# A change to a kernel

A Trainium2 kernel in raw Bass. Each change is traced through the code before it is run; then its result is given, and at the end why.

## The inputs

The reference program's inputs, by name, type and shape:

~~~text
x: float32 [8, 128, 512]
itok_B_1_7: int32 [8]
itok_Bx16_0_63: int32 [8, 16]
itok_B_207_1644: int32 [8]
L0_cond_weight: float32 [512, 512]
L0_cond_bias: float32 [512]
L0_cond_lora_a_weights: float32 [8, 16, 512]
L0_cond_lora_b_weights: float32 [8, 512, 16]
L0_cond_scaling_factors: float32 [8]
L0_attn_w_qkv: float32 [768, 512]
L0_attn_b_qkv: float32 [768]
L0_attn_w_dense: float32 [512, 512]
L0_attn_b_dense: float32 [512]
L0_cond2_Wq: float32 [4096, 512]
L0_cond2_Wk: float32 [1024, 512]
L0_cond2_Wv: float32 [1024, 512]
L0_cond2_Wo: float32 [512, 4096]
L0_cond2_q_norm_w: float32 [128]
L0_cond2_k_norm_w: float32 [128]
L0_cond2_k_cache: float32 [64, 32, 8, 128]
L0_cond2_v_cache: float32 [64, 32, 8, 128]
L0_ffn_W: float32 [512, 512]
L0_ffn_b: float32 [512]
L0_ffn_A: float32 [64, 512]
L0_ffn_B: float32 [512, 64]
L0_ffn_gate_w: float32 [4, 512]
L0_ffn_gate_b: float32 [4]
~~~

## The kernel

This version passes the check below. Parts that the changes do not touch are left out, as marked.

~~~python
from contextlib import ExitStack
import numpy as np
import concourse.bass as bass
from concourse import mybir
ALU = mybir.AluOpType
ACT = mybir.ActivationFunctionType
AX = mybir.AxisListType
F32 = mybir.dt.float32
F32R = mybir.dt.float32r
BF16 = mybir.dt.bfloat16
I32 = mybir.dt.int32
P = 128
B, S, D = 8, 128, 512
KT = D // P
H1, G1, D1 = 32, 8, 16
R1 = 16
C1 = 8
QKV1 = (H1 + 2 * G1) * D1
G, REP, HD = 8, 4, 128
PAGES, PSIZE, NPP = 64, 32, 16
L = PSIZE * NPP
LT = L // P
NT = LT + 1
QKV2 = (REP + 2) * HD
# ... lines 25 to 30 stand in the diff
MAXR, NR = 64, 4
W3 = D + NR + MAXR
# ... lines 33 to 40 left out
def over(ap, n):
    return ap.unsqueeze(1).broadcast_to([ap.shape[0], n, ap.shape[1]])
# ... lines 43 to 94 stand in the diff
        low_ps, low_sb, yt_ps, yt_sb = sem("low_ps"), sem("low_sb"), sem("yt_ps"), sem("yt_sb")
        q_ps, kv_ps, qkv_sb = sem("q_ps"), sem("kv_ps"), sem("qkv_sb")
        rope_ab, rope_done, v_sb = sem("rope_ab"), sem("rope_done"), sem("v_sb")
        qt_ps, kt_ps, qt_sb, bd_sb = sem("qt_ps"), sem("kt_ps"), sem("qt_sb"), sem("bd_sb")
        sc_ps, masked, bias_sb, exp_done = sem("sc_ps"), sem("masked"), sem("bias_sb"), sem("exp_done")
# ... lines 100 to 102 left out
        de_ps, xb_sb, x1_sb, x1_out = sem("de_ps"), sem("xb_sb"), sem("x1_sb"), sem("x1_out")
        xt_ps, xh_sb, xl_sb = sem("xt_ps"), sem("xh_sb"), sem("xl_sb")
        def slots(slot):
            for b in range(-2, B + 1):
# ... lines 107 to 120 stand in the diff
            def load_in(b):
                wait(sp, xb_sb, b)
                sp.dma_start(xin[:], t["x"][bass.ds(b, 1)].rearrange("b s d -> (b s) d")).then_inc(xin_in, 16)
# ... lines 124 to 129 stand in the diff
                    sp.dma_start(dst[:], t[name]).then_inc(signal, 16)
            for c in range(KT):
                sp.dma_start(raw[:, c], t["w2"][0, c]).then_inc(raw_in[c], 16)
            sp.wait_ge(ids_in, 16)
# ... lines 134 to 139 stand in the diff
                    load(b + 2)
                if b > -2:
                    for n in range((b + 1) * EARLY, min(b + 2, B + 1) * EARLY):
# ... lines 143 to 152 stand in the diff
                pe.wait_ge(xt_in, 16 * (a + 1))
                wait(pe, xl_sb, a - 2)
# ... lines 155 to 157 left out
            def cond(a):
                pe.wait_ge(low_sb, a + 1)
                wait(pe, qt_sb, a)
# ... lines 161 to 166 left out
            def project_q(a):
# ... lines 168 to 170 left out
                wait(pe, bd_sb, KT * a)
# ... lines 172 to 174 left out
            def project_kv(a):
# ... lines 176 to 185 left out
            def turn_q(a):
# ... lines 187 to 190 left out
            def scores(b, c):
                if c == 0:
                    pe.wait_ge(qt_sb, b + 1)
                if c % 2 == 0:
                    pe.wait_ge(bd_sb, KT * b + c // 2 + 1)
                wait(pe, masked, 8 * b + c - 1)
# ... lines 197 to 205 left out
            def context(b, half):
# ... lines 207 to 209 left out
                for odd in range(2):
                    pe.wait_ge(pt_sb[odd], 4 * b + 2 * (half + 1))
# ... lines 212 to 216 left out
            def dense(d):
# ... lines 218 to 222 left out
                wait(pe, xl_sb, d)
                for k in range(KT):
                    mm = pe.matmul(ps[:, M0, :], cxt[:, k], wd[:, k], start=k == 0, stop=k == KT - 1)
                mm.then_inc(de_ps, 1)
            def turn_x1(d):
                pe.wait_ge(x1_sb, d + 1)
# ... lines 229 to 251 stand in the diff
                    turn_probs(b, 1)
                    turn_probs(b, 2)
                if inside(b - 1):
                    dense(b - 1)
                if inside(b):
                    scores(b, 7)
                    turn_probs(b, 3)
                if inside(b + 1):
                    turn_k(b + 1)
                if inside(b):
# ... lines 262 to 271 stand in the diff
                if inside(b + 2):
                    low_rank(b + 2)
                if inside(b):
# ... lines 275 to 282 stand in the diff
                act.wait_ge(low_ps, a + 1)
                wait(act, yt_ps, a)
                act.activation(low[:], ps[:, M0, 0:P], ACT.Copy, scale=chosen[:, a:a + 1]).then_inc(low_sb, 1)
# ... lines 286 to 294 left out
            def qt_out(a):
                act.wait_ge(qt_ps, a + 1)
                wait(act, sc_ps, 8 * a)
                act.activation(qt[:].rearrange("p k s -> p (k s)"), ps[:, M1, :], ACT.Copy).then_inc(qt_sb, 1)
# ... lines 299 to 306 left out
            def probs_out(b, c):
                act.wait_ge(pt_ps, 8 * b + c + 1)
                wait(act, pv_done, 2 * b + c // 4 - 1)
                act.activation(pt[:, c].rearrange("p j s -> p (j s)"), ps[:, PT[c % 2], :], ACT.Copy).then_inc(pt_sb[1], 1)
            def context_out(d):
                act.wait_ge(pv_done, 2 * (d + 1))
                wait(act, de_ps, d)
                act.activation(cxt[:].rearrange("p k s -> p (k s)"), ps[:, CTX, :], ACT.Copy).then_inc(cxt_sb, 1)
# ... lines 315 to 325 stand in the diff
                    exponent(b, 3)
                    exponent(b, 4)
                if inside(b - 1):
# ... lines 329 to 335 stand in the diff
                    table_sines(act)
                if inside(b + 1):
                    qt_out(b + 1)
                if inside(b - 1):
# ... lines 340 to 358 stand in the diff
                dve.wait_ge(id_sb, 1)
                dve.tensor_scalar(chosen[:], adapter_f[:], which[:, 0:1], ls[:, 0:1], ALU.is_equal, ALU.mult).then_inc(chosen_sb, 1)
            def kv_out(a):
# ... lines 362 to 364 left out
                dve.tensor_tensor(qkv[:, D:], ps[:, M1, 0:QKV1 - D], b_qkv[:, D:], ALU.add).then_inc(qkv_sb, 1)
            def q_out(a):
# ... lines 367 to 371 left out
                dve.tensor_tensor(qkv[:, 0:D], ps[:, M2, :], b_qkv[:, 0:D], ALU.add).then_inc(qkv_sb, 1)
# ... lines 373 to 381 left out
            def keys_out(a, parts):
# ... lines 383 to 386 left out
                for k in parts:
                    dve.tensor_tensor(bd[:, k], over(ps[:, M2, k * P:(k + 1) * P], 8), wide(blocks[:], P), ALU.mult).then_inc(bd_sb, 1)
            def mask(b, c):
# ... lines 390 to 396 left out
                op.then_inc(masked, 1)
                dve.wait_ge(masked, 8 * b + c + 1)
                dve.tensor_scalar(nb[:, 4 * c:4 * c + 4], mx[:, 4 * c:4 * c + 4], -1.0 / D1, None, ALU.mult).then_inc(bias_sb, 1)
            def probs_out(b, c):
                dve.wait_ge(pt_ps, 8 * b + c + 1)
                wait(dve, pv_done, 2 * b + c // 4 - 1)
                dve.tensor_copy(pt[:, c].rearrange("p j s -> p (j s)"), ps[:, PT[c % 2], :]).then_inc(pt_sb[0], 1)
# ... lines 404 to 407 left out
            def residual(d):
# ... lines 409 to 411 left out
                wait(dve, x1_out, 16 * (d - 1))
                dve.tensor_tensor(x1[:, d % 2], ps[:, M0, :], xb[:, d % 2], ALU.add).then_inc(x1_sb, 1)
            def x1_rest(d):
# ... lines 415 to 423 stand in the diff
                    invert(b, 1)
# ... lines 425 to 433 left out
                if inside(b):
                    mask(b, 5)
# ... lines 436 to 447 stand in the diff
                    mask(b, 7)
# ... lines 449 to 453 left out
                if b == 0:
# ... lines 455 to 462 stand in the diff
                    mask(b + 1, 1)
# ... lines 464 to 471 stand in the diff
                qk = qkv[:, 0:NQK * D1].rearrange("p (h d) -> p h d", d=D1)
                half = D1 // 2
                pool.tensor_tensor(rope_a[:], qk, over(cos[:], NQK), ALU.mult)
                pool.tensor_tensor(rope_b[:, :, 0:half], qk[:, :, half:], over(sin[:, 0:half], NQK), ALU.mult)
                pool.tensor_tensor(rope_b[:, :, half:], qk[:, :, 0:half], over(sin[:, half:], NQK), ALU.mult).then_inc(rope_ab, 1)
            def values(a):
                pool.wait_ge(qkv_sb, 2 * (a + 1))
                wait(pool, pv_done, 2 * a)
                half = G1 // 2
                rows = qkv[:, NQK * D1:].rearrange("p (g d) -> p g d", d=D1)
# ... lines 482 to 484 left out
            def normalize(b, c):
                pool.wait_ge(ri_sb, 8 * b + c + 1)
                pool.tensor_tensor(pr[:, c % 4], pr[:, c % 4], wide(ri[:, 4 * c:4 * c + 4], P), ALU.mult).then_inc(pn_sb, 1)
            def with_bias(b):
                if b == 0:
                    pool.wait_ge(rest_in, 16 * len(rest))
# ... lines 491 to 518 stand in the diff
    key_row = sb("key_row", [P, NT * P])
    token = sb("token", [P, 1])
    inv = sb("inv", [P, HD // 2])
    norms = sb("norms", [P, 2, HD])
    pos = sb("pos", [P, B])
    angle = sb("angle", [P, B, HD // 2])
    turns = sb("turns", [P, B, HD // 2])
# ... lines 526 to 531 left out
    def load_tables(act):
# ... lines 533 to 539 left out
    def table_angles(dve):
# ... lines 541 to 551 left out
    def table_products(dve):
# ... lines 553 to 564 left out
    def table_sines(act):
# ... lines 566 to 569 left out
def phase2_consts(nc, ctx):
    sb = lambda n, s, d: ctx.enter_context(nc.sbuf_tensor(n, s, d))
    return (sb("mask_row", [P, B, NT * P], BF16),
            sb("cw", [P, B, 2, HD], F32), sb("sw", [P, B, 2, HD], F32))
class Item:
    def __init__(self, g, b):
        self.g, self.b = (g, b) if b < B else (g + 1, b - B)
        self.n = self.g * B + self.b
    def ahead(self, k):
        return Item(self.g, self.b + k)
    def before(self):
        if isinstance(self.n, int) and self.n == 0:
            return None
# ... lines 583 to 589 stand in the diff
    NX = NR + MAXR
# ... lines 591 to 599 left out
    x1 = [old[b // 4][:, b % 4 * D:(b % 4 + 1) * D] for b in range(B)]
# ... lines 601 to 604 left out
    first = sb("first", [P, NR])
# ... lines 606 to 624 left out
    def load(sp):
        sp.wait_ge(wql_sb, KT * (G + 1))
        sp.wait_ge(wkvl_sb, G + 1)
        sp.dma_start(bt, t["bt"]).then_inc(weights_in, 16)
# ... lines 629 to 634 stand in the diff
        for b in range(B):
            sp.wait_ge(y_sb, b + 1)
            sp.dma_start(out[b], hacc[:, b]).then_inc(stored, 16)
        sp.wait_ge(stored, 16 * B)
    def turn(pe, b):
        wait(pe, htl_sb, b - 1)
        pe.wait_ge(h_sb, DONE - B + b + 1)
# ... lines 642 to 651 left out
    def gate(pe, b):
# ... lines 653 to 659 left out
        if b == 2:
            pe.wait_ge(ol_sb, DONE)
            pe.wait_ge(h_sb, DONE)
        wait(pe, y_sb, b - 2)
        product(pe, b, gate_of(b), slice(D, W3), True).then_inc(gl_ps, 1)
    def rest(pe, b):
        product(pe, b, rows_of(b), slice(0, D), False).then_inc(f_ps, 1)
    def low_rank(pe, b):
        pe.wait_ge(low_sb, b + 1)
        pe.transpose(lowt_of(b), flat(low[:, b % 2]), ident[:]).then_inc(lowt_ps, 1)
# ... lines 670 to 736 left out
    def low_rest(dve, b):
        dve.wait_ge(lowth_sb, b + 1)
        half = slice(MAXR, 2 * MAXR)
        dve.tensor_tensor(lowt[half, b % 2], lowt_of(b)[half], lowt[half, b % 2], ALU.subtract).then_inc(lowtl_sb, 1)
    def finish(dve, b):
        dve.wait_ge(done_ps, b + 1)
        dve.wait_ge(xb_sb, b + 1)
        dve.tensor_tensor(hacc[:, b], rows_of(b), hacc[:, b], ALU.add).then_inc(y_sb, 1)
# ... lines 745 to 757 left out
    def prepare(pool):
# ... lines 759 to 761 left out
        for b in range(B):
            pool.wait_ge(ht_ps, b + 1)
# ... lines 764 to 798 stand in the diff
        woh_sb, wol_sb = sem("woh_sb"), sem("wol_sb")
# ... lines 800 to 808 left out
        oh_sb, ol_sb, h_sb = sem("oh_sb"), sem("ol_sb"), sem("h_sb")
        flat_ps = ps[:].rearrange("p a b -> p (a b)")
# ... lines 811 to 819 stand in the diff
                    one, two = m.ahead(1), m.ahead(2)
                    slot(m, one if one.exists() else None, two if two.exists() else None, m.before())
# ... lines 822 to 827 left out
        def kv_width(g):
# ... lines 829 to 835 stand in the diff
        def _(sp):
            def chunk(g, c):
                if c < KT:
                    wait(sp, wol_sb, KT * (g - 1) + c + 1)
                else:
                    wait(sp, wql_sb, KT * (g + 1))
                    wait(sp, wkvl_sb, g + 1)
                if isinstance(g, int) and g == G:
                    src = t["w3"][c:c + 1]
                else:
                    src = t["w2"][bass.ds(g, 1), c] if c < KT else t["wo2"][bass.ds(g, 1), c - KT]
                sp.dma_start(raw[:, c % KT, 0:src.shape[-1]], src.rearrange("g p n -> (g p) n")).then_inc(raw_in[c % KT], 16)
            def rows(m):
                wait(sp, kcl_sb, m.n)
                keys = kv_dram[m.b, m.g, :, 0:HD * PSIZE].rearrange("j (d s) -> d j s", d=HD)
                sp.dma_start(ck[:].rearrange("p (j s) -> p j s", s=PSIZE), keys).then_inc(ck_in, 16)
                wait(sp, vcl_sb, m.n)
                for q in range(LT):
                    rows_of = kv_dram[m.b, m.g, :, HD * PSIZE:].rearrange("(t q) (s d) -> q s t d", q=LT, d=HD)[q]
                    sp.dma_start(cv[q * PSIZE:(q + 1) * PSIZE], rows_of).then_inc(cv_in, 16)
            def slot(m, one, two, last):
                if two and two.g == 0 and two.b == 6:
# ... lines 858 to 866 stand in the diff
                        chunk(m.g + 1, c)
# ... lines 868 to 877 stand in the diff
            store(sp)
        @block.tensor
        def _(pe):
            def three(out, lhs, rhs, start=True, stop=True):
                pe.matmul(out, lhs[0], rhs[0], start=start, stop=False)
# ... lines 883 to 888 stand in the diff
                    mm = three(ps[:, bank, 0:cols.stop - cols.start], (x1t_h[:, m.b, k], x1t_l[:, m.b, k]),
                               (w_h[:, k, cols], w_l[:, k, cols]), k == 0, k == KT - 1)
                mm.then_inc(done, 1)
            def project_q(m):
                wait(pe, qtl_sb, m.n)
                project(m, PJQ, slice(0, REP * HD), q_ps)
            def project_kv(m):
# ... lines 896 to 899 left out
            def turn_q(m):
# ... lines 901 to 904 left out
            def turn_new(m):
                pe.wait_ge(kr_sb, m.n + 1)
                pe.transpose(ps[:, PJK, 0:P], ka[:], ident[:]).then_inc(kn_ps, 1)
            def scores(m, h):
# ... lines 909 to 934 left out
            def values_of_lows(m):
                pe.wait_ge(pl_sb, REP * (m.n + 1))
                for h, l, i in value_pairs(m):
# ... lines 938 to 943 stand in the diff
                for h in range(REP):
                    tile = slice(h * P, (h + 1) * P)
                    pe.matmul(ps[:, SM, :], o_h[:, tile], wo_h[:, h], start=h == 0, stop=False)
                    pe.matmul(ps[:, SM, :], o_h[:, tile], wo_l[:, h], start=False, stop=False)
# ... lines 948 to 952 left out
            def slot(m, one, two, last):
                if last:
                    turn_probs(last, 3)
                if one:
                    turn_q(one)
                if m:
                    scores(m, 1)
                if last:
                    values_of_highs(last)
                    values_of_lows(last)
                if m:
                    scores(m, 2)
                    turn_probs(m, 0)
                if two:
                    project_q(two)
                if m:
                    turn_probs(m, 1)
                if one:
                    turn_new(one)
                if m:
                    scores(m, 3)
                if last:
                    out_of_highs(last)
                if m:
                    turn_probs(m, 2)
                if one:
                    scores(one, 0)
                if last:
# ... lines 981 to 987 stand in the diff
            turn_probs(end, 3)
# ... lines 989 to 996 left out
        def _(act):
            def q_weights(g):
                wait(act, q_ps, B * g)
                for c in range(KT):
                    act.wait_ge(raw_in[c], 16 * (2 * g + 1))
                    act.activation(w_h[:, c, 0:D], raw[:, c, 0:D], ACT.Copy).then_inc(wqh_sb, 1)
            def kv_weights(g):
                wait(act, k_ps, B * g)
                cols = slice(D, D + kv_width(g))
                act.activation(w_h[:, :, cols], raw[:, :, cols], ACT.Copy).then_inc(wkvh_sb, 1)
            def out_weights(g, c):
                act.wait_ge(raw_in[c], 16 * (2 * g + 2))
                wait(act, wo_ps, B * g)
                act.activation(wo_h[:, c], raw[:, c, 0:D], ACT.Copy).then_inc(woh_sb, 1)
            def squares(m):
# ... lines 1012 to 1016 left out
            def new_kv(m):
                act.wait_ge(k_ps, m.n + 1)
                wait(act, rstd_sb, m.n)
                act.activation(squares_out[:, REP], ps[:, PJK, 0:HD], ACT.Square, accum_out=ss[:, REP:REP + 1]).then_inc(ksq_sb, 1)
                wait(act, pv_ps, m.n - 3)
                act.activation(vn_h[:, m.b % 4], ps[:, PJK, HD:2 * HD], ACT.Copy).then_inc(vnh_sb, 1)
            def queries(m):
# ... lines 1024 to 1026 left out
            def cache_keys(m):
# ... lines 1028 to 1030 left out
            def new_keys(m):
                act.wait_ge(kn_ps, m.n + 1)
                act.activation(kt_h[:, m.b % 2, L:], ps[:, PJK, 0:P], ACT.Copy).then_inc(knh_sb, 1)
            def cache_values(m):
# ... lines 1035 to 1037 left out
            def exponent(m, h):
                act.wait_ge(nb_sb, REP * m.n + h + 1)
                wait(act, pt_ps, REP * m.n + h - 1)
                act.activation(pf[:, h % 2], sm[:, h % 2], ACT.Exp, bias=nb[:, m.b % 2, h:h + 1],
                               scale=rstd[:, m.b % 4, h:h + 1], accum_out=rs[:, m.b % 2, h:h + 1]).then_inc(exp_sb, 1)
# ... lines 1043 to 1050 left out
            def slot(m, one, two, last):
                if one:
                    new_kv(one)
                if last:
                    high(last, 3)
                if one:
                    queries(one)
                if m and m.b == 6:
                    kv_weights(m.g + 1)
                if m and m.b == 1:
                    out_weights(m.g, 0)
                    out_weights(m.g, 1)
                if m:
                    exponent(m, 0)
                    exponent(m, 1)
                if m and m.b == 1:
                    out_weights(m.g, 2)
                    out_weights(m.g, 3)
                if one:
                    cache_values(one)
                if last:
                    output(last)
                if m:
                    high(m, 0)
                if one:
                    cache_keys(one)
                if m:
                    exponent(m, 2)
                    high(m, 1)
                if one:
                    new_keys(one)
                if two:
                    squares(two)
                if m:
                    high(m, 2)
# ... lines 1086 to 1093 stand in the diff
            h_out(act, 1)
# ... lines 1095 to 1098 left out
        @block.vector
        def _(dve):
            def rope_products(m):
# ... lines 1102 to 1107 left out
            def new_values(m):
                dve.wait_ge(vnh_sb, m.n + 1)
                dve.tensor_tensor(vn_l[:, m.b % 4], ps[:, PJK, HD:2 * HD], vn_h[:, m.b % 4], ALU.subtract).then_inc(vnl_sb, 1)
# ... lines 1111 to 1114 left out
                dve.tensor_tensor(kb[:].rearrange("p (t d) -> p t d", t=2), turned,
                                  sw[:, m.b, 1].rearrange("p (t d) -> p t d", t=2), ALU.mult).then_inc(kab_sb, 1)
            def queries(m):
                dve.wait_ge(qth_sb, m.n + 1)
                dve.tensor_tensor(qt_l[:, m.b % 2], ps[:, PJQ, :], qt_h[:, m.b % 2], ALU.subtract).then_inc(qtl_sb, 1)
            def new_keys(m):
                dve.wait_ge(knh_sb, m.n + 1)
                dve.tensor_tensor(kt_l[:, m.b % 2, L:], ps[:, PJK, 0:P], kt_h[:, m.b % 2, L:], ALU.subtract).then_inc(knl_sb, 1)
            def maxima(m, h):
# ... lines 1124 to 1129 left out
            def bias(m, h):
# ... lines 1131 to 1133 left out
                dve.scalar_tensor_tensor(out=nb[:, k, h:h + 1], in0=mx[:, k, h:h + 1], scalar=-1.0,
                                         in1=rstd[:, m.b % 4, h:h + 1], op0=ALU.mult, op1=ALU.mult).then_inc(nb_sb, 1)
# ... lines 1136 to 1146 left out
            def output(m):
                dve.wait_ge(oh_sb, m.n + 1)
# ... lines 1149 to 1154 stand in the diff
                    low(last, 3)
                if m:
                    bias(m, 0)
                    maxima(m, 1)
                if one:
                    new_values(one)
                if m:
                    invert(m, 0)
                    bias(m, 1)
                if one:
                    queries(one)
                if m:
                    invert(m, 1)
                    maxima(m, 2)
                    bias(m, 2)
                    low(m, 0)
                if m:
                    invert(m, 2)
                if last:
                    output(last)
                if m:
                    low(m, 1)
                if one:
                    new_keys(one)
                if m:
                    maxima(m, 3)
                    bias(m, 3)
                if two:
                    rope_products(two)
                if m:
                    low(m, 2)
                    invert(m, 3)
                if one:
# ... lines 1188 to 1195 stand in the diff
            low(end, 3)
            h_rest(dve, 1)
# ... lines 1198 to 1203 left out
        def _(pool):
            def q_weights(g, cs):
                for c in cs:
                    pool.wait_ge(wqh_sb, KT * g + c + 1)
                    pool.tensor_tensor(w_l[:, c, 0:D], raw[:, c, 0:D], w_h[:, c, 0:D], ALU.subtract).then_inc(wql_sb, 1)
            def kv_weights(g):
                pool.wait_ge(wkvh_sb, g + 1)
                cols = slice(D, D + kv_width(g))
                pool.tensor_tensor(w_l[:, :, cols], raw[:, :, cols], w_h[:, :, cols], ALU.subtract).then_inc(wkvl_sb, 1)
            def out_weights(g, c):
                pool.wait_ge(woh_sb, KT * g + c + 1)
                pool.tensor_tensor(wo_l[:, c], raw[:, c, 0:D], wo_h[:, c], ALU.subtract).then_inc(wol_sb, 1)
            def rms(m):
# ... lines 1217 to 1220 left out
                pool.tensor_scalar(r, ss[:], 1.0 / HD, EPS, ALU.mult, ALU.add).then_inc(ms_sb, 1)
                pool.wait_ge(ms_sb, m.n + 1)
                pool.tensor_tensor(r, r, half[:], ALU.pow).then_inc(rstd_sb, 1)
            def rope_queries(m):
                pool.wait_ge(qab_sb, m.n + 1)
                pool.tensor_tensor(ra[:], ra[:], rb[:], ALU.add).then_inc(qr_sb, 1)
            def rope_keys(m):
# ... lines 1228 to 1232 left out
                pool.tensor_scalar(ka[:], ka[:], rstd[:, m.b % 4, REP:REP + 1], None, ALU.mult).then_inc(kr_sb, 1)
            def cache_values(m):
                pool.wait_ge(vch_sb, m.n + 1)
                pool.tensor_tensor(v_l[:, m.b % 2], cv[:], v_h[:, m.b % 2], ALU.subtract).then_inc(vcl_sb, 1)
            def cache_keys(m):
                pool.wait_ge(kch_sb, m.n + 1)
                pool.tensor_tensor(kt_l[:, m.b % 2, 0:L], ck[:], kt_h[:, m.b % 2, 0:L], ALU.subtract).then_inc(kcl_sb, 1)
            def slot(m, one, two, last):
                if m and m.b == 1:
                    out_weights(m.g, 0)
                if one:
                    rms(one)
                if m and m.b == 1:
                    out_weights(m.g, 1)
                if one:
                    rope_keys(one)
                if m and m.b == 1:
                    out_weights(m.g, 2)
                    out_weights(m.g, 3)
                if one:
                    cache_keys(one)
                    cache_values(one)
                if m and m.b == 6:
                    kv_weights(m.g + 1)
                if two:
                    rope_queries(two)
# ... lines 1259 to 1267 stand in the diff
    x1_dram = nc.dram_tensor("x1", [B, S, D], F32).ap()
    kv_dram = nc.dram_tensor("kv_of_batch", [B, G, NPP, 2 * HD * PSIZE], F32).ap()
    with ExitStack() as ctx:
        sb = lambda n, s, d=F32: ctx.enter_context(nc.sbuf_tensor(n, s, d))
        ident = sb("ident", [P, P])
        raw = sb("raw", [P, KT, QKV2])
# ... lines 1274 to 1289 stand in the diff
    t = {}
    t["x"] = f(i["x"])
    t["xt"] = f(i["x"].reshape(B, S, KT, P).transpose(3, 2, 0, 1))
    rows = lambda w: f(w.T.reshape(KT, P, w.shape[0]).transpose(1, 0, 2))
    t["wc"] = rows(i["L0_cond_weight"])
    t["b_cond"] = f(i["L0_cond_bias"].reshape(KT, P).T)
    t["la"] = rows(i["L0_cond_lora_a_weights"].reshape(P, D))
# ... lines 1297 to 1348 left out
~~~

## The check

Each version is built for the chip and then run in the instruction-level simulator with its race detector on. The run must end, and the outputs must be finite and agree with the reference within bounds. A version can fail by a data race, a semaphore race, a deadlock, NaN or inf, wrong values, a read of memory that it has not written, or a refusal by the build. The simulator fills memory that was never written with NaN and refuses most reads of bytes that still belong to an earlier tile.

## Change 1, to the kernel above

~~~diff
--- before.py
+++ after.py
@@ -25,6 +25,7 @@
 SCALE2 = 1.0 / float(np.sqrt(HD))
 EPS = 1e-6
 EARLY = 13
+LAST = B - 1
 MASKED = -1e30
 TWO_PI = (6.28125, 0.0019350051879882812, 3.019916050e-07)
 RANKS = (8, 16, 32, 64)
@@ -43,52 +44,52 @@
 def gather(sp, t, pages, kv_dram, gathered, n):
     page = sp.value_load(pages[0:1, n:n + 1], min_val=0, max_val=PAGES - 1)
     sp.dma_start(kv_dram[n // NPP, :, n % NPP], t["kv"][bass.ds(page, 1)].rearrange("a g n -> (a g) n")).then_inc(gathered, 16)
-def phase1(nc, t, x1t_h, x1t_l, ident, consts, raw, raw_in, x1_dram, kv_dram, pages, gathered):
-    with ExitStack() as ctx:
-        sb = lambda n, s, d=F32: ctx.enter_context(nc.sbuf_tensor("a_" + n, s, d))
+def phase1(nc, ctx, t, x1t_h, x1t_l, ident, consts, raw, raw_in, x1_dram, kv_dram, pages, gathered, ps):
+    with ExitStack() as memory:
+        sb = lambda n, s, d=F32: memory.enter_context(nc.sbuf_tensor("a_" + n, s, d))
         sem = lambda n: ctx.enter_context(nc.semaphore("a_" + n))
-        ps = ctx.enter_context(nc.psum_tensor("a_ps", [P, 8, 512], F32))
         SC, PT, CTX, M0, M1, M2 = (0, 1), (2, 3), 4, 5, 6, 7
         NQK = H1 + G1
         wc = sb("wc", [P, KT, D])
-        wq = sb("wq", [P, KT, QKV1])
-        wd = sb("wd", [P, KT, D])
-        b_cond = sb("b_cond", [P, KT])
-        b_qkv = sb("b_qkv", [P, QKV1])
-        b_dense = sb("b_dense", [P, D])
-        cos = sb("cos", [P, D1])
-        sin = sb("sin", [P, D1])
-        causal = sb("causal", [P, P])
-        blocks = sb("blocks", [P, 8])
-        adapters = sb("adapters", [P, B], I32)
-        adapter_f = sb("adapter_f", [P, B])
-        which = sb("which", [P, 1])
-        chosen = sb("chosen", [P, B])
         la = sb("la", [P, KT, P])
         lb = sb("lb", [P, D])
-        ls = sb("ls", [P, 1])
+        wq = sb("wq", [P, KT, QKV1])
+        load_tables, table_angles, table_products, table_sines = tables(nc, ctx, memory, t, consts)
+        b_qkv = sb("b_qkv", [P, QKV1])
         xt = sb("xt", [P, KT, P])
-        xin = sb("xin", [P, D])
+        yt = sb("yt", [P, KT, P])
         low = sb("low", [P, P])
-        yt = sb("yt", [P, KT, P])
         qkv = sb("qkv", [P, QKV1])
         rope_a = sb("rope_a", [P, NQK, D1])
         rope_b = sb("rope_b", [P, NQK, D1])
         qr = sb("qr", [P, D])
         kr = sb("kr", [P, G1, 4, D1])
+        b_cond = sb("b_cond", [P, KT])
+        cos = sb("cos", [P, D1])
+        sin = sb("sin", [P, D1])
+        adapters = sb("adapters", [P, B], I32)
+        adapter_f = sb("adapter_f", [P, B])
+        which = sb("which", [P, 1])
+        chosen = sb("chosen", [P, B])
+        ls = sb("ls", [P, 1])
+        bd = sb("bd", [P, KT, 8, P])
+        qt = sb("qt", [P, KT, P])
+        sm = sb("sm", [P, 2, 4, P])
+        pr = sb("pr", [P, 4, 4, P])
+        pt = sb("pt", [P, 8, 4, P])
         vz = sb("vz", [P, G1, 2, D1])
-        qt = sb("qt", [P, KT, P])
-        bd = sb("bd", [P, KT, 8, P])
-        sm = sb("sm", [P, 2, 4, P])
+        cxt = sb("cxt", [P, KT, P])
+        wd = sb("wd", [P, KT, D])
+        b_dense = sb("b_dense", [P, D])
+        causal = sb("causal", [P, P])
+        blocks = sb("blocks", [P, 8])
+        xin = sb("xin", [P, D])
+        xb = sb("xb", [P, 2, D])
+        x1 = sb("x1", [P, 2, D])
         mx = sb("mx", [P, H1])
         nb = sb("nb", [P, H1])
         rs = sb("rs", [P, H1])
         ri = sb("ri", [P, H1])
-        pr = sb("pr", [P, 4, 4, P])
-        pt = sb("pt", [P, 8, 4, P])
-        cxt = sb("cxt", [P, KT, P])
-        xb = sb("xb", [P, 2, D])
-        x1 = sb("x1", [P, 2, D])
         cond_in, qkv_in, rest_in, ids_in = sem("cond_in"), sem("qkv_in"), sem("rest_in"), sem("ids_in")
         adapters_in, id_sb, chosen_sb = sem("adapters_in"), sem("id_sb"), sem("chosen_sb")
         xt_in, xin_in = sem("xt_in"), sem("xin_in")
@@ -107,14 +108,11 @@
                 slot(b)
         def inside(b):
             return 0 <= b < B
-        block = ctx.enter_context(nc.Block())
         cond_weights = ((la, "la"), (wc, "wc"), (lb, "lb"), (b_cond, "b_cond"))
         choice = ((adapters, "adapters"), (ls, "ls"), (which, "which"))
         qkv_weights = ((wq, "wq"), (b_qkv, "b_qkv"), (cos, "cos"), (sin, "sin"), (ident, "ident"))
         rest = ((blocks, "blocks"), (causal, "causal"), (wd, "wd"), (b_dense, "b_dense"))
-        load_tables, table_angles, table_products, table_sines = tables(nc, ctx, t, consts)
-        @block.sync
-        def _(sp):
+        def run_sync(sp, ahead):
             def load(b):
                 wait(sp, yt_ps, b)
                 sp.dma_start(xt[:], t["xt"][:, :, bass.ds(b, 1), :].rearrange("p k b s -> p k (b s)")).then_inc(xt_in, 16)
@@ -124,6 +122,7 @@
             def store(b):
                 sp.wait_ge(x1_sb, b + 1)
                 sp.dma_start(x1_dram[bass.ds(b, 1)].rearrange("b s d -> (b s) d"), x1[:, b % 2]).then_inc(x1_out, 16)
+            cache_rows, first_out_weights = ahead
             load(0)
             for part, signal in ((cond_weights, cond_in), (qkv_weights, qkv_in), (rest, rest_in)):
                 for dst, name in part:
@@ -134,6 +133,13 @@
             def slot(b):
                 if inside(b - 2):
                     store(b - 2)
+                if b == LAST:
+                    sp.wait_ge(gathered, 16 * EARLY * B)
+                    cache_rows(Item(0, 0))
+                if b == LAST + 1:
+                    sp.wait_ge(gathered, 16 * EARLY * (B + 1))
+                    cache_rows(Item(0, 1))
+                    first_out_weights()
                 if inside(b):
                     load_in(b)
                 if inside(b + 2) and b > -2:
@@ -143,10 +149,7 @@
                         gather(sp, t, pages, kv_dram, gathered, n)
             slots(slot)
             store(B - 1)
-            sp.wait_ge(gathered, 16 * EARLY * (B + 1))
-            sp.wait_ge(x1_out, 16 * B)
-        @block.tensor
-        def _(pe):
+        def run_tensor(pe, ahead):
             def low_rank(a):
                 if a == 0:
                     pe.wait_ge(cond_in, 16 * len(cond_weights))
@@ -229,23 +232,33 @@
                 for k in range(KT):
                     mm = pe.transpose(ps[:, M0, k * P:(k + 1) * P], x1[:, d % 2, k * P:(k + 1) * P], ident[:])
                 mm.then_inc(xt_ps, 1)
+            project_next_q, project_next_kv, turn_next_q, turn_next_k, next_scores = ahead
             def slot(b):
                 if inside(b + 1):
                     cond(b + 1)
                 if inside(b - 1):
                     turn_probs(b - 1, 7)
+                if b == LAST + 1:
+                    pe.wait_ge(masked, 8 * B)
+                    next_scores(Item(0, 0), 0)
                 if inside(b):
                     scores(b, 2)
                     scores(b, 3)
                     turn_probs(b, 0)
                 if inside(b + 1):
                     project_q(b + 1)
+                if b == LAST:
+                    pe.wait_ge(qt_sb, B)
+                    project_next_q(Item(0, 0))
                 if inside(b):
                     scores(b, 4)
                 if inside(b - 1):
                     context(b - 1, 1)
                 if inside(b + 1):
                     project_kv(b + 1)
+                if b == LAST:
+                    pe.wait_ge(bd_sb, KT * B)
+                    project_next_kv(Item(0, 0))
                 if inside(b):
                     scores(b, 5)
                     scores(b, 6)
@@ -262,10 +275,17 @@
                     turn_probs(b, 4)
                 if inside(b + 1):
                     turn_q(b + 1)
+                if b == LAST:
+                    turn_next_q(Item(0, 0))
                 if inside(b - 1):
                     turn_x1(b - 1)
                 if inside(b):
                     context(b, 0)
+                if b == LAST:
+                    turn_next_k(Item(0, 0))
+                    project_next_q(Item(0, 1))
+                if b == LAST + 1:
+                    project_next_kv(Item(0, 1))
                 if inside(b + 1):
                     scores(b + 1, 0)
                     scores(b + 1, 1)
@@ -275,8 +295,7 @@
                     turn_probs(b, 5)
                     turn_probs(b, 6)
             slots(slot)
-        @block.scalar
-        def _(act):
+        def run_scalar(act, ahead):
             def low_out(a):
                 if a == 0:
                     act.wait_ge(chosen_sb, 1)
@@ -315,11 +334,14 @@
             def x1_high(d):
                 act.wait_ge(xt_ps, d + 1)
                 act.activation(x1t_h[:, bass.ds(d, 1)].rearrange("p b k s -> p (b k s)"), ps[:, M0, :], ACT.Copy).then_inc(xh_sb, 1)
+            next_weights, next_squares, next_kv, next_queries, next_cache_keys, next_keys, next_cache_values = ahead
             def slot(b):
                 if inside(b + 1):
                     y_out(b + 1)
                 if inside(b - 1):
                     probs_out(b - 1, 7)
+                if b == LAST + 1:
+                    next_cache_values(Item(0, 0))
                 if inside(b):
                     exponent(b, 1)
                     exponent(b, 2)
@@ -329,7 +351,13 @@
                     context_out(b - 1)
                 if inside(b):
                     exponent(b, 5)
+                if b == LAST:
+                    next_squares(Item(0, 0))
+                if inside(b):
                     exponent(b, 6)
+                if b == LAST:
+                    next_kv(Item(0, 0))
+                if inside(b):
                     probs_out(b, 1)
                     probs_out(b, 3)
                 if b == -1:
@@ -340,19 +368,26 @@
                     x1_high(b - 1)
                 if inside(b):
                     exponent(b, 7)
+                if b == LAST:
+                    next_queries(Item(0, 0))
+                    next_cache_keys(Item(0, 0))
+                    next_keys(Item(0, 0))
                 if inside(b + 2):
                     low_out(b + 2)
                 if inside(b + 1):
                     exponent(b + 1, 0)
                 if inside(b):
                     probs_out(b, 5)
+                if b == LAST - 1:
+                    next_weights()
+                if b == LAST:
+                    next_squares(Item(0, 1))
             act.dma_start(pages[:], t["pages"]).then_inc(ids_in, 16)
             for dst, name in choice:
                 act.dma_start(dst[:], t[name]).then_inc(adapters_in, 16)
             load_tables(act)
             slots(slot)
-        @block.vector
-        def _(dve):
+        def run_vector(dve, ahead):
             def choose_adapters():
                 dve.wait_ge(adapters_in, 16 * len(choice))
                 dve.tensor_copy(adapter_f[:], adapters[:]).then_inc(id_sb, 1)
@@ -415,9 +450,13 @@
                 dve.wait_ge(xh_sb, d + 1)
                 dve.tensor_tensor(x1t_l[:, bass.ds(d, 1)].rearrange("p b k s -> p (b k s)"), ps[:, M0, :],
                                   x1t_h[:, bass.ds(d, 1)].rearrange("p b k s -> p (b k s)"), ALU.subtract).then_inc(xl_sb, 1)
+            next_products, next_values, next_queries, next_keys, next_maxima = ahead
             def slot(b):
                 if inside(b - 1):
                     probs_out(b - 1, 6)
+                if b == LAST + 1:
+                    next_maxima(Item(0, 0), 0)
+                    next_products(Item(0, 1))
                 if inside(b):
                     probs_out(b, 0)
                     mask(b, 2)
@@ -436,12 +475,16 @@
                     mask(b, 6)
                     invert(b, 4)
                     probs_out(b, 2)
+                if b == LAST:
+                    next_products(Item(0, 0))
                 if inside(b + 1):
                     rope_sum(b + 1)
                 if inside(b):
                     invert(b, 5)
                 if inside(b - 1):
                     residual(b - 1)
+                if b == LAST:
+                    next_values(Item(0, 0))
                 if inside(b + 1):
                     keys_out(b + 1, range(1))
                 if inside(b):
@@ -455,8 +498,12 @@
                     table_products(dve)
                 if inside(b + 1):
                     mask(b + 1, 0)
+                if b == LAST:
+                    next_queries(Item(0, 0))
                 if inside(b):
                     invert(b, 7)
+                if b == LAST:
+                    next_keys(Item(0, 0))
                 if inside(b + 1):
                     keys_out(b + 1, range(1, KT))
                     invert(b + 1, 0)
@@ -464,8 +511,7 @@
             choose_adapters()
             table_angles(dve)
             slots(slot)
-        @block.gpsimd
-        def _(pool):
+        def run_gpsimd(pool, ahead):
             def rope(a):
                 pool.wait_ge(qkv_sb, 2 * (a + 1))
                 wait(pool, rope_done, a)
@@ -491,28 +537,45 @@
                 pool.wait_ge(xin_in, 16 * (b + 1))
                 wait(pool, x1_sb, b - 1)
                 pool.tensor_tensor(xb[:, b % 2], xin[:], b_dense[:], ALU.add).then_inc(xb_sb, 1)
+            next_q_weights, next_kv_weights, next_queries, next_rms, next_keys, next_cache_keys, next_cache_values = ahead
             def slot(b):
                 if inside(b):
                     normalize(b, 0)
                     normalize(b, 1)
                     values(b)
                     normalize(b, 2)
+                if b == LAST:
+                    next_kv_weights(0)
                 if inside(b + 1):
                     rope(b + 1)
                 if inside(b):
                     normalize(b, 3)
                     normalize(b, 4)
+                if b == LAST:
+                    next_queries(Item(0, 0))
+                if inside(b):
                     with_bias(b)
                     normalize(b, 5)
+                if b == LAST:
+                    next_rms(Item(0, 0))
+                    next_keys(Item(0, 0))
+                if inside(b):
                     normalize(b, 6)
                     normalize(b, 7)
+                if b == LAST - 1:
+                    next_q_weights(0, range(KT))
+                if b == LAST:
+                    next_cache_keys(Item(0, 0))
+                    next_cache_values(Item(0, 0))
+                    next_queries(Item(0, 1))
             pool.memset(vz[:], 0.0).then_inc(zero_sb, 1)
             pool.wait_ge(zero_sb, 1)
             pool.wait_ge(qkv_in, 16 * len(qkv_weights))
             slots(slot)
-def tables(nc, ctx, t, consts):
+    return (run_sync, run_tensor, run_scalar, run_vector, run_gpsimd), (xl_sb, x1_out)
+def tables(nc, ctx, memory, t, consts):
     mask_row, cw, sw = consts
-    sb = lambda n, s, d=F32: ctx.enter_context(nc.sbuf_tensor("t_" + n, s, d))
+    sb = lambda n, s, d=F32: memory.enter_context(nc.sbuf_tensor("t_" + n, s, d))
     sem = lambda n: ctx.enter_context(nc.semaphore("t_" + n))
     lens = sb("lens", [P, B], I32)
     lenf = sb("lenf", [P, B])
@@ -583,7 +646,7 @@
         return Item(self.g, self.b - 1) if self.b else Item(self.g - 1, B - 1)
     def exists(self):
         return not (isinstance(self.g, int) and self.g >= G)
-def phase3(nc, ctx, t, ident, w_h, w_l, x1t_l, cw, sw, raw, hacc, x1_dram, out, ps,
+def phase3(nc, ctx, t, ident, w_h, w_l, x1t_l, cw, sw, raw, hacc, x1_dram, out, ps, x1_out,
            k_ps, qab_sb, kab_sb, wql_sb, wkvl_sb, mx_sb, pl_sb, ol_sb, h_sb):
     sb = lambda n, s, d=F32: ctx.enter_context(nc.sbuf_tensor("c_" + n, s, d))
     sem = lambda n: ctx.enter_context(nc.semaphore("c_" + n))
@@ -629,6 +692,7 @@
         sp.dma_start(b_ffn, t["b_ffn"]).then_inc(weights_in, 16)
         sp.wait_ge(qab_sb, DONE)
         sp.wait_ge(kab_sb, DONE)
+        sp.wait_ge(x1_out, 16 * B)
         for b in range(B):
             sp.dma_start(x1[b], x1_dram[b]).then_inc(x1_in, 16)
     def store(sp):
@@ -764,35 +828,36 @@
             pool.tensor_tensor(hacc[:, b], x1[b], b_ffn, ALU.add).then_inc(xb_sb, 1)
     return ((load_small, load, store), (begin, first_rows, more_rows, batches), (h_out, split_b, rows_act),
             (h_rest, choose, rows_dve), prepare)
-def phase2(nc, t, x1t_h, x1t_l, ident, consts, raw, raw_in, w_h, w_l, hacc, kv_dram, x1_dram, out, pages, gathered):
+def phase2(nc, t, x1t_h, x1t_l, ident, consts, raw, raw_in, half, kv_dram, x1_dram, out, pages, gathered, ps, first_stage):
     mask_row, cw, sw = consts
     with ExitStack() as ctx:
         sb = lambda n, s, d=F32: ctx.enter_context(nc.sbuf_tensor("b_" + n, s, d))
         sem = lambda n: ctx.enter_context(nc.semaphore("b_" + n))
-        ps = ctx.enter_context(nc.psum_tensor("b_ps", [P, 8, 512], F32))
+        (sync_first, tensor_first, scalar_first, vector_first, gpsimd_first), (xl_sb, x1_out) = first_stage
         SC, PT, OT, SM, PJQ, PJK = 0, 2, 4, 5, 6, 7
         NK = NT * P
         CUT = NK // 2
         LEAD = 512 - CUT
-        half = sb("half", [P, REP + 1])
-        wo_h, wo_l = sb("wo_h", [P, REP, D], F32R), sb("wo_l", [P, REP, D], F32R)
+        w_h, w_l = sb("w_h", [P, KT, QKV2], F32R), sb("w_l", [P, KT, QKV2], F32R)
         ck = sb("ck", [P, L])
         cv = sb("cv", [P, LT, HD])
         squares_out = sb("squares_out", [P, REP + 1, HD])
-        ss = sb("ss", [P, REP + 1])
-        rstd = sb("rstd", [P, 4, REP + 1])
         ra, rb = sb("ra", [P, REP, HD]), sb("rb", [P, REP, HD])
         ka, kb = sb("ka", [P, HD]), sb("kb", [P, HD])
         qt_h, qt_l = sb("qt_h", [P, 2, REP * P], F32R), sb("qt_l", [P, 2, REP * P], F32R)
         kt_h, kt_l = sb("kt_h", [P, 2, NK], F32R), sb("kt_l", [P, 2, NK], F32R)
+        vn_h, vn_l = sb("vn_h", [P, 4, HD], F32R), sb("vn_l", [P, 4, HD], F32R)
+        ss = sb("ss", [P, REP + 1])
+        rstd = sb("rstd", [P, 4, REP + 1])
         v_h, v_l = sb("v_h", [P, 2, LT, HD], F32R), sb("v_l", [P, 2, LT, HD], F32R)
-        vn_h, vn_l = sb("vn_h", [P, 4, HD], F32R), sb("vn_l", [P, 4, HD], F32R)
         sm = sb("sm", [P, 2, NK])
         pf = sb("pf", [P, 2, NK])
         mx, nb = sb("mx", [P, 2, REP]), sb("nb", [P, 2, REP])
         rs, ri = sb("rs", [P, 2, REP]), sb("ri", [P, 2, REP])
         p_h, p_l = sb("p_h", [P, NT, REP * P], F32R), sb("p_l", [P, NT, REP * P], F32R)
         o_h, o_l = sb("o_h", [P, REP * P], F32R), sb("o_l", [P, REP * P], F32R)
+        wo_h, wo_l = sb("wo_h", [P, REP, D], F32R), sb("wo_l", [P, REP, D], F32R)
+        hacc = sb("hacc", [P, B, D])
         const_sb = sem("const_sb")
         ck_in, cv_in = sem("ck_in"), sem("cv_in")
         wqh_sb, wql_sb, wkvh_sb, wkvl_sb = sem("wqh_sb"), sem("wql_sb"), sem("wkvh_sb"), sem("wkvl_sb")
@@ -811,9 +876,6 @@
         score_row = flat_ps[:, SC * 512 + LEAD:SC * 512 + LEAD + NK]
         turned_row = flat_ps[:, PT * 512:PT * 512 + NK].rearrange("p (i s) -> p i s", s=P)
         def slots(eng, slot):
-            zero, one = Item(0, 0), Item(0, 1)
-            slot(None, None, zero, None)
-            slot(None, zero, one, None)
             def head(g):
                 for b in range(B):
                     m = Item(g, b)
@@ -829,7 +891,7 @@
             return W3 - D if isinstance(g, int) and g == G else QKV2 - D
         end = Item(G - 1, B - 1)
         sp_ffn, pe_ffn, act_ffn, dve_ffn, pool_ffn = phase3(
-            nc, ctx, t, ident, w_h, w_l, x1t_l, cw, sw, raw, hacc, x1_dram, out, ps,
+            nc, ctx, t, ident, w_h, w_l, x1t_l, cw, sw, raw, hacc, x1_dram, out, ps, x1_out,
             k_ps, qab_sb, kab_sb, wql_sb, wkvl_sb, mx_sb, pl_sb, ol_sb, h_sb)
         block = ctx.enter_context(nc.Block())
         @block.sync
@@ -858,9 +920,9 @@
                     sp.wait_ge(gathered, 16 * NPP * B)
                 if two:
                     rows(two)
-                if two and two.g == 0 and two.b < 4:
-                    first = EARLY * (B + 1)
-                    for n in range(first + 3 * two.b, min(first + 3 * (two.b + 1), B * NPP)):
+                if two and two.g == 0 and two.b in (2, 3, 4, 5):
+                    first = EARLY * (B + 1) + 3 * (two.b - 2)
+                    for n in range(first, min(first + 3, B * NPP)):
                         gather(sp, t, pages, kv_dram, gathered, n)
                 if m and m.b == 3:
                     for c in range(KT):
@@ -868,10 +930,11 @@
                 if m and m.b == 7 and one:
                     for c in range(KT, 2 * KT):
                         chunk(m.g + 1, c)
-                if not m and one:
-                    for c in range(KT, 2 * KT):
-                        chunk(0, c)
+            def first_out_weights():
+                for c in range(KT, 2 * KT):
+                    chunk(0, c)
             load_small, load, store = sp_ffn
+            sync_first(sp, (rows, first_out_weights))
             load_small(sp)
             slots(sp, slot)
             load(sp)
@@ -883,6 +946,8 @@
                 pe.matmul(out, lhs[0], rhs[1], start=False, stop=False)
                 return pe.matmul(out, lhs[1], rhs[0], start=False, stop=stop)
             def project(m, bank, cols, done):
+                if m.g == 0:
+                    pe.wait_ge(xl_sb, m.b + 1)
                 for k in range(KT):
                     if m.b == 0 and done is q_ps:
                         pe.wait_ge(wql_sb, KT * m.g + k + 1)
@@ -938,6 +1003,8 @@
                     mm = pe.matmul(ps[:, OT, :], h, p_l[:, i], start=False, stop=i == LT)
                 mm.then_inc(pv_ps, 1)
             def out_of_highs(m):
+                if m.n == 0:
+                    pe.wait_ge(xl_sb, B)
                 pe.wait_ge(oh_sb, m.n + 1)
                 pe.wait_ge(wol_sb, KT * (m.g + 1))
                 wait(pe, h_sb, m.n)
@@ -981,7 +1048,7 @@
                     out_of_lows(last)
                 if two:
                     project_kv(two)
-            pe.wait_ge(const_sb, 2)
+            tensor_first(pe, (project_q, project_kv, turn_q, turn_new, scores))
             begin, first_rows, more_rows, batches = pe_ffn
             slots(pe, slot)
             begin(pe)
@@ -1086,8 +1153,10 @@
                     exponent(m, 3)
                 if m and m.b == 5:
                     q_weights(m.g + 1)
-            q_weights(0)
-            kv_weights(0)
+            def first_weights():
+                q_weights(0)
+                kv_weights(0)
+            scalar_first(act, (first_weights, squares, new_kv, queries, cache_keys, new_keys, cache_values))
             h_out, split_b, rows_act = act_ffn
             slots(act, slot)
             h_out(act, 0)
@@ -1149,6 +1218,9 @@
                 dve.tensor_tensor(o_l[:], ps[:, OT, :], o_h[:], ALU.subtract).then_inc(ol_sb, 1)
             def accumulate(m):
                 dve.wait_ge(wo_ps, m.n + 1)
+                if m.g == 0:
+                    dve.tensor_copy(hacc[:, m.b], ps[:, SM, :]).then_inc(h_sb, 1)
+                    return
                 dve.tensor_tensor(hacc[:, m.b], ps[:, SM, :], hacc[:, m.b], ALU.add).then_inc(h_sb, 1)
             def slot(m, one, two, last):
                 if last:
@@ -1188,8 +1260,7 @@
                     maxima(one, 0)
                 if last:
                     accumulate(last)
-            dve.memset(hacc[:], 0.0).then_inc(const_sb, 1)
-            dve.wait_ge(const_sb, 2)
+            vector_first(dve, (rope_products, new_values, queries, new_keys, maxima))
             h_rest, choose, rows_dve = dve_ffn
             slots(dve, slot)
             h_rest(dve, 0)
@@ -1259,9 +1330,8 @@
                 if m and m.b == 5:
                     q_weights(m.g + 1, range(KT))
             pool.memset(half[:], -0.5).then_inc(const_sb, 1)
-            q_weights(0, range(KT))
-            kv_weights(0)
-            pool.wait_ge(const_sb, 2)
+            pool.wait_ge(const_sb, 1)
+            gpsimd_first(pool, (q_weights, kv_weights, rope_queries, rms, rope_keys, cache_keys, cache_values))
             slots(pool, slot)
             pool_ffn(pool)
 def build_program(nc, t, out):
@@ -1274,16 +1344,13 @@
         pages = sb("pages", [1, B * NPP], I32)
         gathered = ctx.enter_context(nc.semaphore("gathered"))
         raw_in = [ctx.enter_context(nc.semaphore(f"raw_in{c}")) for c in range(KT)]
-        with ExitStack() as inner:
-            sb2 = lambda n, s, d: inner.enter_context(nc.sbuf_tensor(n, s, d))
-            x1t_h = sb2("x1t_h", [P, B, KT, P], F32R)
-            x1t_l = sb2("x1t_l", [P, B, KT, P], F32R)
-            consts = phase2_consts(nc, inner)
-            phase1(nc, t, x1t_h, x1t_l, ident, consts, raw, raw_in, x1_dram, kv_dram, pages, gathered)
-            hacc = sb2("hacc", [P, B, D], F32)
-            w_h = sb2("w_h", [P, KT, QKV2], F32R)
-            w_l = sb2("w_l", [P, KT, QKV2], F32R)
-            phase2(nc, t, x1t_h, x1t_l, ident, consts, raw, raw_in, w_h, w_l, hacc, kv_dram, x1_dram, out, pages, gathered)
+        ps = ctx.enter_context(nc.psum_tensor("ps", [P, 8, 512], F32))
+        x1t_h = sb("x1t_h", [P, B, KT, P], F32R)
+        x1t_l = sb("x1t_l", [P, B, KT, P], F32R)
+        half = sb("half", [P, REP + 1])
+        consts = phase2_consts(nc, ctx)
+        first_stage = phase1(nc, ctx, t, x1t_h, x1t_l, ident, consts, raw, raw_in, x1_dram, kv_dram, pages, gathered, ps)
+        phase2(nc, t, x1t_h, x1t_l, ident, consts, raw, raw_in, half, kv_dram, x1_dram, out, pages, gathered, ps, first_stage)
 def host_arrays(**i):
     f = lambda a: np.ascontiguousarray(a)
     arange = lambda n: np.arange(n, dtype=np.float32)
~~~

### Trace

1. Hunks in order.
- `LAST = B - 1` = 7.
- phase1: SBUF tensors now come from the local stack `memory`, semaphores from the shared `ctx`. The tensor order is changed and `ps` is passed in.
- The Block is removed and the five engine bodies become `run_*` functions. The tail waits `gathered, 16 * EARLY * (B + 1)` and `x1_out, 16 * B` are removed.
- Slot 7 on every engine, and slots 6 and 8 on some, gain phase-2 calls, most of them for Item(0,0) and Item(0,1).
- phase3 `load` gains `sp.wait_ge(x1_out, 16 * B)`.
- phase2: tensors are reordered; `w_h`, `w_l` and `hacc` move inside; the two lead-in slots are dropped; the gather range is shifted.
- `project` and `out_of_highs` gain `xl_sb` waits. `accumulate` copies for g = 0 and the memset goes.
- build_program allocates one `ps` and `half`.

2. Lifetimes. `memory` closes when phase1 returns, before phase2 allocates, so phase-2 tensors take phase-1 addresses. The code now runs in one Block, and only semaphores order old uses against new ones. Bytes per partition, from a common base:
- Phase 1, about: wc, la, lb 0–12288; wq to 24576; printed tables to 32612, with lines 526–531 left out, which may add U; b_qkv to 35684; xt 37732; yt 39780; low 40292; qkv 43364; rope_a/b 48484; qr, kr 52580; small ones 52828; bd 69212; qt 71260; sm 75356; pr 83548; pt 99932; vz, cxt 103004; wd 111196; b_dense, causal, blocks 113788; xin 115836; xb 119932; x1 124028. All after the tables shift by U.
- Phase 2, about: w_h 0–12288; w_l to 24576; ck, cv 28672; squares_out 31232; ra, rb 35328; ka, kb 36352; qt_h, qt_l 44544; kt_h, kt_l 54784; vn 58880; ss, rstd 58980; v_h, v_l 67172; sm 72292; pf 77412; small 77540; p_h, p_l 98020; o 102116; wo_h 110308; wo_l 118500; hacc 134884.

3. Are the weights written too early? ACT writes w_h at the end of slot 6, after y_out(7) and after cond(7) on PE. Lines 286–294 are left out, so y_out's own wait is unseen. Pool writes w_l after rope(7), whose `pool.wait_ge(qkv_sb, 2 * (a + 1))` = 16 implies both projections of item 7 have been read out. wq is dead.

4. SP in slot 7: are the cache rows safe? By then gathers 0–103 are issued and the wait is 16·104, exact. Slot 8 waits 16·117, and slot 7 issued through 116. ck and cv lie on table bytes, and store(5)'s x1_sb wait puts DVE past slot 0's table_products. The later gathers start at 117, 120, 123 and 126 and stop at 128, so all pages are covered.

5. bd against vn and ss. ACT writes ss after exponent(7,5). Offset 58880 falls in bd[1] or bd[0] if U is below about 6,000 bytes, in kr or an earlier tensor if U is larger; bd[1] and bd[0] are read by scores c ≤ 3, already finished.

6. PSUM. Bank 6 is freed by `qt_sb, B`, bank 7 by `bd_sb, KT * B`, banks 0 and 1 by `masked, 8 * B`. Bank 5 gets `xl_sb, B` before out_of_highs(0).

7. Bank 7 again: PE `turn_next_k(Item(0, 0))` precedes `project_next_q(Item(0, 1))`. In the old lead-in project_q(one) came first, and its `wait(pe, qtl_sb, m.n)` = 1 put DVE queries(0), hence new_values(0), before turn_new(0). Now turn_new waits only on `kr_sb`. Does anything earlier on PE cover new_values' read of `ps[:, PJK, HD:2 * HD]`? context(7,0) needs `pt_sb[0]` ≥ 30, met by DVE probs_out(7,2), which precedes next_values. x1_sb 7 comes from residual(6), also before it. ACT's read is covered, since probs_out(7,3) follows next_kv. The DVE read is not covered by printed lines. The PSUM page of the Trainium skill says a TensorE write and a VectorE read in one bank and quadrant collide even at disjoint columns. Lines 1228–1232 of rope_keys are left out and could hold a wait, so this stays a possible fault.

8. hacc against x1. The old code ended phase 1 with `sp.wait_ge(x1_out, 16 * B)`, and hacc was another allocation after that Block. Now hacc[0] spans about 118500–120548 and hacc[1] reaches about 122596, while x1[:, 0] is about 119932–121980 and x1[:, 1] about 121980–124028, plus U.

Who reads x1 late? `sp.dma_start(x1_dram[...], x1[:, b % 2]).then_inc(x1_out, 16)` for stores 6 and 7, issued in slot 8 and after slots.

Who waits for those? DVE residual(7) has `wait(dve, x1_out, 16 * (d - 1))` = 96, and with eight stores that is the last printed DVE wait on x1_out. The value 128 is awaited only in phase3's `load(sp)`, after `qab_sb, DONE`, long after all g = 0 accumulates.

9. Could another chain reach DVE's first hacc write? accumulate(0) waits `wo_ps, 1`. That depends on wo weights, whose loads SP issues after store(6) and before store(7). Following on the same queue does not help: the DMA page of the Trainium skill says completion is not FIFO per issuing engine, and the ordering a kernel has is the completion semaphore. Store(7) is not even issued before those weight loads, and its completion is consumed by nobody until load. So `dve.tensor_copy(hacc[:, m.b], ps[:, SM, :])` writes bytes that store(6) or store(7) may still be reading, and no printed semaphore orders them.

10. Remaining places. Removing the memset is covered by the g = 0 copy. Each lead-in call (squares, new_kv, cache rows, rms, maxima and so on) has a replacement. maxima(0,0) writes sm after invert(7,7), which stands behind exponent(7,7). `const_sb` has one increment and pool waits 1. No cycle shows: slot 8's SP wait on vcl_sb 1 needs ACT's cache_values, which stands behind phase-1 probabilities and slot 7's calls on ACT and waits for the cv rows that SP loads in slot 7.

11. Weighing. The x1 store against the hacc write is unordered on every schedule as printed; the bank-7 pair is probably unordered too. Both are races rather than wrong numbers, since the stores usually finish well before. The forecast is a report from the race detector, most likely on x1/hacc or on bank 7, with a pass only if the detector treats one queue's DMAs as ordered and left-out lines close the other.

Verdict before the run: it fails with a data race (chance of passing: 17 in 100).

### Result

The version passed the check. It also gave the right result on a Trainium2 chip.

## Why change 1 passed

A near version deadlocked:

~~~text
DeadlockException: Deadlock detected!
simulate(): machine quiescent with 38 timeline(s) still parked — deadlock:
  core 0 I-13002: parked on SemWait { wait: SyncWait { sync_type: semaphore, id: 152, ant_name: Some("b_cv_in"), wait_mode: sem_ge_imm, wait_value: Some(448), wait_reg: None }, receive_overhead_ns: 4 }
  core 0 I-17543: parked on SemWait { wait: SyncWait { sync_type: semaphore, id: 191, ant_name: Some("b_ph_sb"), wait_mode: sem_ge_imm, wait_value: Some(21), wait_reg: None }, receive_overhead_ns: 7 }
[cut]
~~~

From that version to this one:

~~~diff
--- before.py
+++ after.py
@@ -921,7 +921,7 @@
                 if two:
                     rows(two)
-                if two and two.g == 0 and two.b < 4:
-                    first = EARLY * (B + 1)
-                    for n in range(first + 3 * two.b, min(first + 3 * (two.b + 1), B * NPP)):
+                if two and two.g == 0 and two.b in (2, 3, 4, 5):
+                    first = EARLY * (B + 1) + 3 * (two.b - 2)
+                    for n in range(first, min(first + 3, B * NPP)):
                         gather(sp, t, pages, kv_dram, gathered, n)
                 if m and m.b == 3:
~~~

The easiest place to break is the page gathers, since the two lead-in slots are gone. `EARLY * (B + 1)` = 117 of the 128 gathers are issued in the first stage; the other 11 must follow before `sp.wait_ge(gathered, 16 * NPP * B)` = 2048. The first remaining slot has `two.b` = 2. `two.b in (2, 3, 4, 5)` issues 117–119, 120–122, 123–125 and 126–127.

The near version's `two.b < 4` fires only at 2 and 3, issuing 123–127. Gathers 117–122 never go out, so the count stops at 122 · 16 = 1952. SP then stalls before item 6's rows. The message's `b_cv_in` 448 is seven items of 64, item 6 included; `b_ph_sb` 21 is likely a consequence. This rule is in the code.

The reuse of x1 by hacc holds too. Store 7 is issued before `rows(two)` for item 2, and DVE runs `maxima(one, 0)` for item 2 before `accumulate(last)` for item 0. Each of these DMAs spans all 16 engines, and the DMA page says a later descriptor's completion guarantees that earlier ones on that queue have finished reading. That the detector uses this rule is likely, not shown.

The trace in hindsight. Step 9 went wrong. It followed only `wo_ps, 1` to the weight loads and said no printed semaphore ordered `dve.tensor_copy(hacc[:, m.b], ps[:, SM, :])` after store 7. It skipped `maxima(one, 0)`, which stands just before `accumulate(last)` and depends on item 2's rows, issued after store 7. It also took the page's warning about a later k = 1 DMA for this case; here each DMA uses all 16 engines, and only the store's reads matter.

Step 7 left a fault open that is not there, and step 11 was wrong to call it probable. `kab_sb` must come from `new_values`: `vector_first` receives no other function that could feed the keys. Its increment follows the `vn_l` read on DVE, and `kr_sb`, for which `turn_new` waits, is raised from those products; the wait on `kab_sb` between them is inferred, since it would stand in the left-out lines 1228–1232. So the passing version has neither named fault. Step 4's gather count was right but not recognised as the main risk.

To carry over. When lead-in slots are removed, recount the work that was keyed to their indices against the later wait's total. When a DMA's source bytes are reused, check whether a later DMA on all the same rings is consumed before the new write, since its completion shows that the earlier reads have ended.
